# A change to a kernel

A Trainium2 kernel in Tile. Each change is traced through the code before it is run; then its result is given, and at the end why.

## The kernel

This version passes the check below.

~~~python
from contextlib import ExitStack
import concourse.bass as bass
import concourse.tile as tile
from concourse import mybir
from concourse._compat import with_exitstack
from concourse.masks import make_identity
F32 = mybir.dt.float32
BF16 = mybir.dt.bfloat16
I32 = mybir.dt.int32
AF = mybir.ActivationFunctionType
ALU = mybir.AluOpType
AX = mybir.AxisListType
PSUM = bass.MemoryType.PSUM
DRAM = bass.MemoryType.DRAM
P = 128
NEG = -1.0e30
HEADS = 16
HD = 16
SLOT = 32
@with_exitstack
def decoder_layer(
    ctx: ExitStack,
    tc: tile.TileContext,
    x: bass.AP,
    cross: bass.AP,
    pre_w: bass.AP,
    in_wT: bass.AP,
    conv_w: bass.AP,
    conv_b: bass.AP,
    poles: bass.AP,
    resid: bass.AP,
    skip: bass.AP,
    out_wT: bass.AP,
    post_w: bass.AP,
    l1T: bass.AP,
    l2T: bass.AP,
    l3T: bass.AP,
    wq: bass.AP,
    bq: bass.AP,
    wk: bass.AP,
    bk: bass.AP,
    wv: bass.AP,
    bv: bass.AP,
    wcq: bass.AP,
    bcq: bass.AP,
    wck: bass.AP,
    bck: bass.AP,
    wcv: bass.AP,
    bcv: bass.AP,
    wp: bass.AP,
    bp: bass.AP,
    u1: bass.AP,
    v1: bass.AP,
    b1: bass.AP,
    u2: bass.AP,
    v2: bass.AP,
    b2: bass.AP,
    out: bass.AP,
):
    nc = tc.nc
    B, T, D = x.shape
    TC, CC = cross.shape[1:]
    KD = D // P
    NT = T // P
    NZ = 3 * KD
    NS = poles.shape[2]
    FF = l1T.shape[1]
    FT = 112
    NF = FF // FT
    RANK, DFF = v1.shape
    NH = DFF // P
    G = HEADS * SLOT // P
    HPG = HEADS // G
    assert T == 512 and D == 256 and TC == 64 and CC == P and B <= 32 and FF == NF * FT
    turn = [0]
    def evac(dst, src, bias=None):
        turn[0] ^= 1
        if turn[0]:
            if bias is None:
                nc.vector.tensor_copy(dst, src)
            else:
                nc.vector.tensor_scalar(dst, src, bias, None, ALU.add)
        elif bias is None:
            nc.scalar.copy(dst, src)
        else:
            nc.scalar.activation(dst, src, AF.Identity, bias=bias)
    const = ctx.enter_context(tc.tile_pool(name="const", bufs=1))
    dram = ctx.enter_context(tc.tile_pool(name="dram", bufs=1, space=DRAM))
    slabp = ctx.enter_context(tc.tile_pool(name="slab", bufs=1))
    ident = const.tile([P, P], F32, name="ident")
    make_identity(nc, ident)
    identb = const.tile([P, P], BF16, name="identb")
    nc.vector.tensor_copy(identb, ident)
    mask_qk = const.tile([P, P], BF16, name="mask_qk")
    nc.gpsimd.memset(mask_qk, 0.0)
    nc.gpsimd.affine_select(
        out=mask_qk, in_=mask_qk, compare_op=ALU.is_ge, fill=NEG, base=0,
        pattern=[[-1, P]], channel_multiplier=1,
    )
    mask_kq = const.tile([P, P], BF16, name="mask_kq")
    nc.gpsimd.memset(mask_kq, 0.0)
    nc.gpsimd.affine_select(
        out=mask_kq, in_=mask_kq, compare_op=ALU.is_ge, fill=NEG, base=0,
        pattern=[[1, P]], channel_multiplier=-1,
    )
    mhalf = const.tile([P, NT], F32, name="mhalf")
    nc.gpsimd.memset(mhalf, -0.5)
    slab = [slabp.tile([P, KD * T], F32, name=f"slab{b}") for b in range(B)]
    hpad = dram.tile([D, P + T], F32, name="hpad")
    yconv = dram.tile([B, D, T], F32, name="yconv")
    def rsqrt(pool, src, scale, eps):
        t = pool.tile([P, NT], F32, name="rs_t")
        nc.gpsimd.tensor_scalar(t, src, scale, eps, ALU.mult, ALU.add)
        r = pool.tile([P, NT], F32, name="rs_r")
        nc.gpsimd.tensor_tensor(r, t, mhalf, ALU.pow)
        return r
    def rms_scale(pool, src):
        sq = pool.tile([P, NT], F32, name="rms_sq")
        for c in range(NT):
            junk = pool.tile([P, D], F32, name="rms_junk")
            nc.scalar.activation(junk, src[:, c, :], AF.Square, accum_out=sq[:, c : c + 1])
        return rsqrt(pool, sq, 1.0 / D, 1e-6)
    def layernorm(pool, dst, src):
        st = pool.tile([P, NT, 6], F32, name="ln_st")
        mv = pool.tile([P, NT, 2], F32, name="ln_mv")
        for c in range(NT):
            nc.vector.bn_stats(st[:, c, :], src[:, c, :])
            nc.vector.bn_aggr(mv[:, c, :], st[:, c, :])
        r = rsqrt(pool, mv[:, :, 1], 1.0, 1e-5)
        for c in range(NT):
            nc.vector.tensor_scalar(
                dst[:, c, :], src[:, c, :], mv[:, c, 0:1], r[:, c : c + 1], ALU.subtract, ALU.mult
            )
    def to_channels(psum, tag, dst, src):
        for k in range(KD):
            ps = psum.tile([P, T], F32, name="tr", tag=tag)
            for c in range(NT):
                nc.tensor.transpose(ps[:, bass.ts(c, P)], src[:, c, bass.ts(k, P)], ident)
            evac(dst[:, k, :], ps)
    with tc.tile_pool(name="hgen", bufs=2) as hgen:
        steps_i = hgen.tile([P, T], I32, name="steps_i", bufs=1)
        nc.gpsimd.iota(steps_i, pattern=[[-1, T]], base=T - 1, channel_multiplier=0)
        steps = hgen.tile([P, T], F32, name="steps", bufs=1)
        nc.vector.tensor_copy(steps, steps_i)
        lp = hgen.tile([P, KD, NS], F32, name="lp", bufs=1)
        nc.sync.dma_start(out=lp, in_=poles)
        rs = hgen.tile([P, KD, NS], F32, name="rs", bufs=1)
        nc.sync.dma_start(out=rs, in_=resid)
        sk = hgen.tile([P, KD], F32, name="sk", bufs=1)
        nc.sync.dma_start(out=sk, in_=skip)
        for k in range(KD):
            h = hgen.tile([P, P + T], F32, name="h")
            nc.gpsimd.memset(h[:, T:], 0.0)
            for n in range(NS):
                e = hgen.tile([P, T], F32, name="e")
                nc.scalar.activation(e, steps, AF.Exp, scale=lp[:, k, n : n + 1])
                if n == 0:
                    nc.vector.tensor_scalar(h[:, 0:T], e, rs[:, k, n : n + 1], None, ALU.mult)
                else:
                    nc.vector.scalar_tensor_tensor(
                        h[:, 0:T], e, rs[:, k, n : n + 1], h[:, 0:T], ALU.mult, ALU.add
                    )
            nc.vector.tensor_tensor(h[:, T - 1 : T], h[:, T - 1 : T], sk[:, k : k + 1], ALU.add)
            nc.sync.dma_start(out=hpad[bass.ts(k, P), :], in_=h)
    w2a = ExitStack()
    with tc.tile_pool(name="xv", bufs=1) as xvp:
        xv_all = xvp.tile([P, NT * D * B + 32], F32, name="xv_all")
        nc.gpsimd.memset(xv_all[:, NT * D * B :], 0.0)
        xv = xv_all[:, 0 : NT * D * B].rearrange("p (j d b) -> p j d b", j=NT, d=D)
        with tc.tile_pool(name="w1", bufs=1) as wpool, tc.tile_pool(name="p1", bufs=2) as wk1, tc.tile_pool(
            name="ps1", bufs=8, space=PSUM
        ) as ps1:
            inw = wpool.tile([P, KD, 3 * D], F32, name="inw")
            nc.scalar.dma_start(out=inw, in_=in_wT.rearrange("(k p) f -> p k f", p=P))
            prew = wpool.tile([P, KD], F32, name="prew")
            nc.scalar.dma_start(out=prew, in_=pre_w)
            cw = wpool.tile([P, NZ, 3], F32, name="cw")
            nc.scalar.dma_start(out=cw, in_=conv_w)
            cb = wpool.tile([P, NZ], F32, name="cb")
            nc.scalar.dma_start(out=cb, in_=conv_b)
            for k in range(KD):
                nc.vector.tensor_scalar(inw[:, k, :], inw[:, k, :], prew[:, k : k + 1], None, ALU.mult)
            for b in range(B):
                xt = wk1.tile([P, NT, D], F32, name="xt")
                nc.sync.dma_start(out=xt, in_=x[b].rearrange("(c p) d -> p c d", p=P))
                r = rms_scale(wk1, xt)
                for c in range(NT):
                    nc.vector.tensor_scalar(xt[:, c, :], xt[:, c, :], r[:, c : c + 1], None, ALU.mult)
                xnT = wk1.tile([P, KD, T], F32, name="xnT")
                to_channels(ps1, "mm", xnT, xt)
                zs = []
                for m in range(NZ):
                    z = ps1.tile([P, T], F32, name="z", tag="mm")
                    for k in range(KD):
                        nc.tensor.matmul(
                            z, inw[:, k, bass.ts(m, P)], xnT[:, k, :], start=(k == 0), stop=(k == KD - 1)
                        )
                    if m < KD:
                        t = slab[b][:, bass.ts(m, T)]
                    else:
                        t = wk1.tile([P, T], F32, name=f"z{m}")
                    nc.scalar.activation(t, z, AF.Identity, bias=cb[:, m : m + 1], scale=cw[:, m, 2:3])
                    for lag in (1, 2):
                        nc.vector.scalar_tensor_tensor(
                            t[:, lag:], z[:, 0 : T - lag], cw[:, m, 2 - lag : 3 - lag], t[:, lag:],
                            ALU.mult, ALU.add,
                        )
                    zs.append(t)
                for k in range(KD):
                    nc.gpsimd.tensor_tensor(zs[KD + k], zs[KD + k], zs[2 * KD + k], ALU.mult)
                for jp in range(NT // 2):
                    ps = ps1.tile([P, 2, D], F32, name="xvt", tag="mm")
                    for jj in range(2):
                        for k in range(KD):
                            nc.tensor.transpose(
                                ps[:, jj, bass.ts(k, P)], zs[KD + k][:, bass.ts(2 * jp + jj, P)], ident
                            )
                    evac(xv[:, 2 * jp : 2 * jp + 2, :, b], ps)
        w2 = w2a.enter_context(tc.tile_pool(name="w2a", bufs=1, side="right"))
        outw = w2.tile([P, KD, D], F32, name="outw")
        nc.scalar.dma_start(out=outw, in_=out_wT.rearrange("(k p) f -> p k f", p=P))
        postw = w2.tile([P, KD], F32, name="postw")
        nc.scalar.dma_start(out=postw, in_=post_w)
        w_l1 = w2.tile([P, KD, FF], F32, name="w_l1")
        nc.scalar.dma_start(out=w_l1, in_=l1T.rearrange("(k p) f -> p k f", p=P))
        w_l2 = w2.tile([P, KD, FF], F32, name="w_l2")
        nc.scalar.dma_start(out=w_l2, in_=l2T.rearrange("(k p) f -> p k f", p=P))
        w_l3 = w2.tile([FT, NF, D], F32, name="w_l3")
        nc.scalar.dma_start(out=w_l3, in_=l3T.rearrange("(n p) f -> p n f", p=FT))
        for k in range(KD):
            nc.gpsimd.tensor_scalar(w_l1[:, k, :], w_l1[:, k, :], postw[:, k : k + 1], None, ALU.mult)
            nc.gpsimd.tensor_scalar(w_l2[:, k, :], w_l2[:, k, :], postw[:, k : k + 1], None, ALU.mult)
        with tc.tile_pool(name="p2", bufs=4) as wk2, tc.tile_pool(name="ps2", bufs=6, space=PSUM) as ps2:
            for d0 in range(0, D, 4):
                blocks = wk2.tile([P, 4, T], F32, name="blocks")
                hp = hpad[d0 : d0 + 4, :]
                src = bass.AP(hp.tensor, hp.offset, [[1, P], [P + T, 4], [1, T]])
                nc.sync.dma_start(out=blocks, in_=src)
                ps = ps2.tile([P, T], F32, name="yc")
                for j in range(NT):
                    for c in range(4):
                        nc.tensor.matmul(
                            ps[bass.ts(c, 32), 0 : T - j * P],
                            xv_all[:, bass.ds((j * D + d0 + c) * B, 32)],
                            blocks[:, c, j * P :],
                            start=(j == 0), stop=(j == NT - 1),
                        )
                ysb = wk2.tile([P, T], F32, name="ysb")
                nc.vector.tensor_copy(ysb, ps[:, ::-1])
                for c in range(4):
                    nc.scalar.dma_start(out=yconv[:, d0 + c, :], in_=ysb[c * 32 : c * 32 + B, :])
    with tc.tile_pool(name="p3", bufs=2) as wk3, tc.tile_pool(name="ps3", bufs=8, space=PSUM) as ps3:
        for b in range(B):
            yt = wk3.tile([P, KD, T], F32, name="yt")
            nc.sync.dma_start(out=yt, in_=yconv[b].rearrange("(k p) t -> p k t", p=P))
            xt = wk3.tile([P, NT, D], F32, name="xt")
            nc.sync.dma_start(out=xt, in_=x[b].rearrange("(c p) d -> p c d", p=P))
            nc.gpsimd.tensor_tensor(
                yt.rearrange("p k t -> p (k t)"), yt.rearrange("p k t -> p (k t)"), slab[b], ALU.mult
            )
            y1 = wk3.tile([P, NT, D], F32, name="y1")
            for cp in range(NT // 2):
                ps = ps3.tile([P, 2, D], F32, name="o", tag="mm")
                for cc in range(2):
                    for k in range(KD):
                        nc.tensor.matmul(
                            ps[:, cc, :], yt[:, k, bass.ts(2 * cp + cc, P)], outw[:, k, :],
                            start=(k == 0), stop=(k == KD - 1),
                        )
                sl = slice(2 * cp, 2 * cp + 2)
                nc.vector.tensor_tensor(y1[:, sl, :], ps, xt[:, sl, :], ALU.add)
            r = rms_scale(wk3, y1)
            zm = wk3.tile([P, NT, D], F32, name="zm", bufs=1)
            for c in range(NT):
                nc.vector.tensor_scalar(zm[:, c, :], y1[:, c, :], r[:, c : c + 1], None, ALU.mult)
            zmT = wk3.tile([P, KD, T], F32, name="zmT")
            to_channels(ps3, "mm", zmT, zm)
            nc.gpsimd.tensor_tensor(xt, xt, y1, ALU.add)
            gT = wk3.tile([FT, NF, T], F32, name="gT")
            for f in range(NF):
                pa = ps3.tile([FT, T], F32, name="pa", tag="mm")
                pb = ps3.tile([FT, T], F32, name="pb", tag="mm")
                for dst, w in ((pa, w_l1), (pb, w_l2)):
                    for k in range(KD):
                        nc.tensor.matmul(
                            dst, w[:, k, bass.ts(f, FT)], zmT[:, k, :], start=(k == 0), stop=(k == KD - 1)
                        )
                ge = wk3.tile([FT, T], F32, name="ge")
                nc.scalar.activation(ge, pa, AF.Gelu_apprx_tanh)
                nc.vector.tensor_tensor(gT[:, f, :], pb, ge, ALU.mult)
            for cp in range(NT // 2):
                ps = ps3.tile([P, 2, D], F32, name="o3", tag="mm")
                for cc in range(2):
                    for f in range(NF):
                        nc.tensor.matmul(
                            ps[:, cc, :], gT[:, f, bass.ts(2 * cp + cc, P)], w_l3[:, f, :],
                            start=(f == 0), stop=(f == NF - 1),
                        )
                sl = slice(2 * cp, 2 * cp + 2)
                nc.vector.tensor_tensor(xt[:, sl, :], ps, xt[:, sl, :], ALU.add)
            layernorm(wk3, slab[b].rearrange("p (c d) -> p c d", c=NT), xt)
    w2a.close()
    w3 = ctx.enter_context(tc.tile_pool(name="w2b", bufs=1))
    def load(src, shape, name):
        t = w3.tile(shape, F32, name=name)
        nc.scalar.dma_start(out=t, in_=src)
        return t
    def rows(src, name):
        return load(src.rearrange("(k p) f -> p k f", p=P), [P, src.shape[0] // P, src.shape[1]], name)
    wq_s, wk_s, wcq_s, wv_s = rows(wq, "wq_s"), rows(wk, "wk_s"), rows(wcq, "wcq_s"), rows(wv, "wv_s")
    wck_s = load(wck, [CC, HEADS * SLOT], "wck_s")
    wcv_s = load(wcv, [CC, D], "wcv_s")
    wp_s, u1_s, u2_s = rows(wp, "wp_s"), rows(u1, "u1_s"), rows(u2, "u2_s")
    v1_s = load(v1, [RANK, DFF], "v1_s")
    v2_s = w3.tile([RANK + 1, D], F32, name="v2_s")
    nc.scalar.dma_start(out=v2_s[0:RANK, :], in_=v2)
    nc.scalar.dma_start(out=v2_s[RANK : RANK + 1, :], in_=b2)
    b1_s = load(b1, [P, NH], "b1_s")
    bq_s, bk_s = load(bq, [P, G], "bq_s"), load(bk, [P, G], "bk_s")
    bcq_s, bck_s = load(bcq, [P, G], "bcq_s"), load(bck, [P, G], "bck_s")
    bv_s = load(bv.to_broadcast([P, D]), [P, D], "bv_s")
    bcv_s = load(bcv.to_broadcast([P, D]), [P, D], "bcv_s")
    bp_s = load(bp.to_broadcast([P, D]), [P, D], "bp_s")
    v_aug, vc_aug, maxes, q_ones = [], [], [], []
    for n in range(2):
        t = w3.tile([P, NT, HEADS, SLOT], F32, name=f"v_aug{n}")
        nc.gpsimd.memset(t, 0.0)
        nc.gpsimd.memset(t[:, :, :, 0:1], 1.0)
        v_aug.append(t)
        t = w3.tile([P, HEADS // 2, 2, SLOT], F32, name=f"vc_aug{n}")
        nc.gpsimd.memset(t, 0.0)
        nc.gpsimd.memset(t[0:TC, :, 0, 0:1], 1.0)
        nc.gpsimd.memset(t[TC:P, :, 1, 0:1], 1.0)
        vc_aug.append(t)
        t = w3.tile([RANK + 1, T], F32, name=f"q_ones{n}")
        nc.gpsimd.memset(t[RANK : RANK + 1, :], 1.0)
        q_ones.append(t)
    for n in range(4):
        t = w3.tile([P, NT, HPG, SLOT], F32, name=f"maxes{n}")
        nc.gpsimd.memset(t, 0.0)
        maxes.append(t)
    wk4 = ctx.enter_context(tc.tile_pool(name="p4", bufs=2))
    ps4 = ctx.enter_context(tc.tile_pool(name="ps4", bufs=2, space=PSUM))
    scale = 1.0 / float(HD) ** 0.5
    ctxT = w3.tile([CC, B * TC], F32, name="ctxT")
    cflat = cross.rearrange("b k c -> (b k) c")
    for n in range(B * TC // P):
        ct = wk4.tile([P, CC], F32, name="ct")
        nc.sync.dma_start(out=ct, in_=cflat[bass.ts(n, P), :])
        ps = ps4.tile([P, CC], F32, name="ctp", tag="mm")
        nc.tensor.transpose(ps, ct, ident)
        evac(ctxT[:, bass.ts(n, P)], ps)
    nmax = [0]
    def next_maxes():
        nmax[0] = (nmax[0] + 1) % len(maxes)
        return maxes[nmax[0]]
    def with_max(q, mx, name):
        ps = ps4.tile([P, T], F32, name="mxt", tag="mm")
        for i in range(NT):
            nc.tensor.transpose(ps[:, bass.ts(i, P)], mx[:, i, :, :], ident)
        qa = wk4.tile([P, T], F32, name=name)
        nc.vector.tensor_tensor(qa, ps, q, ALU.add)
        return qa
    def normalized(av, dst, name):
        ysb = wk4.tile([P, T], F32, name="ysb")
        evac(ysb, av)
        ps = ps4.tile([P, NT * HPG, SLOT], F32, name="nt", tag="mm")
        for i in range(NT):
            nc.tensor.transpose(ps[:, i * HPG : (i + 1) * HPG, :], ysb[:, bass.ts(i, P)], ident)
        rd = wk4.tile([P, NT * HPG, 1], F32, name="rd")
        nc.vector.reciprocal(rd, ps[:, :, 0:1])
        nc.vector.tensor_tensor(
            dst,
            ps[:, :, 1 : 1 + HD].rearrange("p (i r) d -> p i r d", i=NT),
            rd.to_broadcast([P, NT * HPG, HD]).rearrange("p (i r) d -> p i r d", i=NT),
            ALU.mult,
        )
    def attention(b, xT, ytok):
        va, vc = v_aug[b % 2], vc_aug[b % 2]
        for jp in range(NT // 2):
            ps = ps4.tile([P, 2, D], F32, name="v", tag="mm")
            for jj in range(2):
                for k in range(KD):
                    nc.tensor.matmul(
                        ps[:, jj, :], xT[:, k, bass.ts(2 * jp + jj, P)], wv_s[:, k, :],
                        start=(k == 0), stop=(k == KD - 1),
                    )
            for jj in range(2):
                nc.vector.tensor_tensor(
                    va[:, 2 * jp + jj, :, 1 : 1 + HD],
                    ps[:, jj, :].rearrange("p (h d) -> p h d", h=HEADS),
                    bv_s.rearrange("p (h d) -> p h d", h=HEADS),
                    ALU.add,
                )
        ctb = ctxT[:, bass.ts(b, TC)]
        ps = ps4.tile([P, G, TC], F32, name="kc", tag="mm")
        for g in range(G):
            nc.tensor.matmul(ps[:, g, :], wck_s[:, bass.ts(g, P)], ctb, start=True, stop=True)
        kc = wk4.tile([P, G, TC], F32, name="kc_s")
        for g in range(G):
            evac(kc[:, g, :], ps[:, g, :], bck_s[:, g : g + 1])
        ps = ps4.tile([P, D], F32, name="vc", tag="mm")
        for half in range(2):
            part = slice(half * TC, (half + 1) * TC)
            nc.tensor.matmul(ps[part, :], ctb, wcv_s, start=True, stop=True)
            nc.vector.tensor_tensor(
                vc[part, :, half, 1 : 1 + HD],
                ps[part, :].rearrange("p (h e d) -> p h e d", e=2, d=HD)[:, :, half, :],
                bcv_s[part, :].rearrange("p (h e d) -> p h e d", e=2, d=HD)[:, :, half, :],
                ALU.add,
            )
        def scores(g):
            qkc = []
            for w, bias, name in ((wq_s, bq_s, "q"), (wk_s, bk_s, "k"), (wcq_s, bcq_s, "cq")):
                ps = ps4.tile([P, T], F32, name="qp", tag="mm")
                for k in range(KD):
                    nc.tensor.matmul(
                        ps, w[:, k, bass.ts(g, P)], xT[:, k, :], start=(k == 0), stop=(k == KD - 1)
                    )
                t = wk4.tile([P, T], F32, name=name)
                evac(t, ps, bias[:, g : g + 1])
                qkc.append(t)
            q, kk, cq = qkc
            mx, mxc = next_maxes(), next_maxes()
            for rp in range(HPG // 2):
                for i in range(NT):
                    n = (i + 1) * P
                    sc = ps4.tile([P, 2, T], F32, name="sa", tag="sc")
                    for rr in range(2):
                        hd = bass.ts(2 * rp + rr, SLOT)
                        nc.tensor.matmul(
                            sc[:, rr, 0:n], q[hd, bass.ts(i, P)], kk[hd, 0:n], start=True, stop=False
                        )
                        nc.tensor.matmul(sc[:, rr, i * P : n], identb, mask_qk, start=False, stop=True)
                    nc.vector.tensor_reduce(
                        mx[:, i, 2 * rp : 2 * rp + 2, 0:1], sc[:, :, 0:n], AX.X, ALU.max, negate=True
                    )
                sc = ps4.tile([P, 2, NT, P], F32, name="ca", tag="sc")
                for i in range(NT):
                    for rr in range(2):
                        hd = bass.ts(2 * rp + rr, SLOT)
                        nc.tensor.matmul(
                            sc[:, rr, i, 0:TC], cq[hd, bass.ts(i, P)], kc[hd, g, :], start=True, stop=True
                        )
                for rr in range(2):
                    nc.vector.tensor_reduce(
                        mxc[:, :, 2 * rp + rr, 0:1], sc[:, rr, :, 0:TC], AX.X, ALU.max, negate=True
                    )
            qa = with_max(q, mx, "qa")
            cqa = with_max(cq, mxc, "cqa")
            return kk, qa, cqa
        def sums(g, kk, qa, cqa):
            av = ps4.tile([P, T], F32, name="av", tag="av")
            for rp in range(HPG // 2):
                for j in range(NT):
                    n = T - j * P
                    sc = ps4.tile([P, 2, T], F32, name="sb", tag="sc")
                    for rr in range(2):
                        hd = bass.ts(2 * rp + rr, SLOT)
                        nc.tensor.matmul(
                            sc[:, rr, 0:n], kk[hd, bass.ts(j, P)], qa[hd, j * P :], start=True, stop=False
                        )
                        nc.tensor.matmul(sc[:, rr, 0:P], identb, mask_kq, start=False, stop=True)
                    ex = wk4.tile([P, 2, T], F32, name="ex", tag="ex", bufs=4)
                    nc.scalar.activation(ex[:, :, 0:n], sc[:, :, 0:n], AF.Exp, scale=scale)
                    for rr in range(2):
                        r = 2 * rp + rr
                        nc.tensor.matmul(
                            av[bass.ts(r, SLOT), j * P :], va[:, j, g * HPG + r, :], ex[:, rr, 0:n],
                            start=(j == 0), stop=(j == NT - 1),
                        )
            normalized(av, ytok[:, :, g * HPG : (g + 1) * HPG, :], "s")
            sc = ps4.tile([P, 2, T], F32, name="cb", tag="sc")
            for rp in range(HPG // 2):
                for rr in range(2):
                    hd = bass.ts(2 * rp + rr, SLOT)
                    nc.tensor.matmul(
                        sc[rr * TC : (rr + 1) * TC, rp, :], kc[hd, g, :], cqa[hd, :], start=True, stop=True
                    )
            ex = wk4.tile([P, 2, T], F32, name="cex", tag="ex", bufs=4)
            nc.scalar.activation(ex, sc, AF.Exp, scale=scale)
            av = ps4.tile([P, T], F32, name="cav", tag="av")
            for rp in range(HPG // 2):
                nc.tensor.matmul(
                    av[bass.ts(rp, 2 * SLOT), :], vc[:, g * HPG // 2 + rp, :, :], ex[:, rp, :],
                    start=True, stop=True,
                )
            yc = wk4.tile([P, NT, HPG, HD], F32, name="yc")
            normalized(av, yc, "c")
            yg = ytok[:, :, g * HPG : (g + 1) * HPG, :]
            nc.gpsimd.tensor_tensor(yg, yg, yc, ALU.add)
        ready = scores(0)
        for g in range(G):
            after = scores(g + 1) if g + 1 < G else None
            sums(g, *ready)
            ready = after
    def ffn(b, xT, res):
        ps = ps4.tile([RANK, T], F32, name="pt", tag="mm")
        for k in range(KD):
            nc.tensor.matmul(ps, u1_s[:, k, :], xT[:, k, :], start=(k == 0), stop=(k == KD - 1))
        pT = wk4.tile([RANK, T], F32, name="pT", bufs=1)
        evac(pT, ps)
        acc = ps4.tile([RANK, T], F32, name="qacc", tag="av")
        for f in range(NH):
            ps = ps4.tile([P, T], F32, name="hp", tag="mm")
            nc.tensor.matmul(ps, v1_s[:, bass.ts(f, P)], pT, start=True, stop=True)
            hT = wk4.tile([P, T], F32, name="hT")
            nc.scalar.activation(hT, ps, AF.Gelu_apprx_tanh, bias=b1_s[:, f : f + 1])
            nc.tensor.matmul(acc, u2_s[:, f, :], hT, start=(f == 0), stop=(f == NH - 1))
        qT = q_ones[b % 2]
        evac(qT[0:RANK, :], acc)
        for cp in range(NT // 2):
            ps = ps4.tile([P, 2, D], F32, name="of", tag="mm")
            for cc in range(2):
                nc.tensor.matmul(ps[:, cc, :], qT[:, bass.ts(2 * cp + cc, P)], v2_s, start=True, stop=True)
            sl = slice(2 * cp, 2 * cp + 2)
            nc.vector.tensor_tensor(res[:, sl, :], ps, res[:, sl, :], ALU.add)
    for b in range(B):
        res = slab[b].rearrange("p (c d) -> p c d", c=NT)
        xT = wk4.tile([P, KD, T], F32, name="xT", tag="xT", bufs=3)
        to_channels(ps4, "mm", xT, res)
        for c in range(NT):
            nc.gpsimd.tensor_tensor(res[:, c, :], res[:, c, :], bp_s, ALU.add)
        ytok = wk4.tile([P, NT, HEADS, HD], F32, name="ytok")
        attention(b, xT, ytok)
        yT = wk4.tile([P, KD, T], F32, name="yT", tag="xT", bufs=3)
        to_channels(ps4, "mm", yT, ytok.rearrange("p c h d -> p c (h d)"))
        for cp in range(NT // 2):
            ps = ps4.tile([P, 2, D], F32, name="oa", tag="mm")
            for cc in range(2):
                for k in range(KD):
                    nc.tensor.matmul(
                        ps[:, cc, :], yT[:, k, bass.ts(2 * cp + cc, P)], wp_s[:, k, :],
                        start=(k == 0), stop=(k == KD - 1),
                    )
            sl = slice(2 * cp, 2 * cp + 2)
            nc.vector.tensor_tensor(res[:, sl, :], ps, res[:, sl, :], ALU.add)
        layernorm(wk4, res, res)
        x2T = wk4.tile([P, KD, T], F32, name="x2T", tag="xT", bufs=3)
        to_channels(ps4, "mm", x2T, res)
        ffn(b, x2T, res)
        layernorm(wk4, res, res)
        nc.sync.dma_start(out=out[b].rearrange("(c p) d -> p c d", p=P), in_=res)
def _columns(a, n):
    return a.reshape(n, -1).T
def _slots(a, first=0.0):
    import numpy as np
    lead = a.shape[:-1]
    out = np.zeros((*lead, HEADS, SLOT), a.dtype)
    out[..., 0] = first
    out[..., 1 : 1 + HD] = a.reshape(*lead, HEADS, HD)
    return out.reshape(*lead, HEADS * SLOT)
def kernel(**inputs):
    import numpy as np
    import concourse.bacc as bacc
    from concourse.bass_utils import run_bass_kernel_spmd
    a = {k: np.asarray(v) for k, v in inputs.items()}
    at = {k[len("L0_attn_"):]: v for k, v in a.items() if k.startswith("L0_attn_")}
    xa = {k[len("L0_xattn_"):]: v for k, v in a.items() if k.startswith("L0_xattn_")}
    ff = {k[len("L0_ffn_"):]: v for k, v in a.items() if k.startswith("L0_ffn_")}
    x = a["x"]
    kd = x.shape[2] // P
    g = HEADS * SLOT // P
    def by_channel(v):
        return v.reshape(kd, P, -1).transpose(1, 0, 2)
    args = [
        ("x", x),
        ("ctx", a["ctx_512"]),
        ("pre_w", _columns(at["pre_norm_w"], kd)),
        ("in_wT", at["in_proj_w"].T),
        ("conv_w", at["short_w"].reshape(3 * kd, P, 3).transpose(1, 0, 2)),
        ("conv_b", _columns(at["short_b"], 3 * kd)),
        ("poles", by_channel(at["log_poles"])),
        ("resid", by_channel(at["residues"])),
        ("skip", _columns(at["D_skip"], kd)),
        ("out_wT", at["out_proj_w"].T),
        ("post_w", _columns(at["post_norm_w"], kd)),
        ("l1T", at["l1_w"].T),
        ("l2T", at["l2_w"].T),
        ("l3T", at["l3_w"].T),
        ("wq", _slots(xa["Wq"])),
        ("bq", _columns(_slots(xa["bq"]), g)),
        ("wk", _slots(xa["Wk"])),
        ("bk", _columns(_slots(xa["bk"], 1.0), g)),
        ("wv", xa["Wv"]),
        ("bv", xa["bv"][None]),
        ("wcq", _slots(xa["Wcq"])),
        ("bcq", _columns(_slots(xa["bcq"]), g)),
        ("wck", _slots(xa["Wck"])),
        ("bck", _columns(_slots(xa["bck"], 1.0), g)),
        ("wcv", xa["Wcv"]),
        ("bcv", xa["bcv"][None]),
        ("wp", xa["Wp"]),
        ("bp", xa["bp"][None]),
        ("u1", ff["U1"]),
        ("v1", ff["V1"]),
        ("b1", _columns(ff["b1"], ff["b1"].shape[0] // P)),
        ("u2", ff["U2"]),
        ("v2", ff["V2"]),
        ("b2", ff["b2"][None]),
    ]
    nc = bacc.Bacc("TRN2", target_bir_lowering=False, num_devices=1)
    arrays, aps = {}, []
    for name, v in args:
        v = np.ascontiguousarray(v)
        arrays[f"in_{name}"] = v
        aps.append(nc.dram_tensor(f"in_{name}", v.shape, mybir.dt.from_np(v.dtype), kind="ExternalInput").ap())
    aps.append(nc.dram_tensor("out_0", x.shape, F32, kind="ExternalOutput").ap())
    with tile.TileContext(nc) as tc:
        decoder_layer(tc, *aps)
    r = run_bass_kernel_spmd(nc, [arrays], core_ids=[0])
    return r.results[0]["out_0"]
~~~

## The check

Each version is built for the chip and then run in the instruction-level simulator with its race detector on. The run must end, and the outputs must be finite and agree with the reference within bounds. A version can fail by a data race, a semaphore race, a deadlock, NaN or inf, wrong values, a read of memory that it has not written, or a refusal by the build. The simulator fills memory that was never written with NaN and refuses most reads of bytes that still belong to an earlier tile. Tile gives a tile its slot at its first write; tiles of one tag take their slots in the order in which the code first writes them, while other ready work may be reordered; a deadlock over slots is found when the kernel is built. The race detector takes semaphore waits and drains, with what follows from them, as order. Queue order serves between TensorE's matmuls and transposes, except in the row-tile case below; on another engine it does not order a compute instruction's write after an earlier compute instruction's read, whatever the distance. It also counts as data races, when nothing orders them, two engines on one PSUM bank and 32-partition quadrant, reads included; two matmuls from different row tiles of one tiling mode into one bank and quadrant; and two Pool instructions in which different Q7 cores both read or both write the same 16 partitions, the cores being counted from each operand's start partition. A wait on an engine's compute instruction covers its earlier compute instructions. Most reads of SBUF or PSUM bytes last written under another tensor's name are refused, padding included.

## Change 1, to the kernel above

~~~diff
--- before.py
+++ after.py
@@ -321,12 +321,15 @@
     bv_s = load(bv.to_broadcast([P, D]), [P, D], "bv_s")
     bcv_s = load(bcv.to_broadcast([P, D]), [P, D], "bcv_s")
     bp_s = load(bp.to_broadcast([P, D]), [P, D], "bp_s")
-    v_aug, vc_aug, maxes, q_ones = [], [], [], []
+    v_aug, kc_diag, vc_aug, maxes, q_ones = [], [], [], [], []
     for n in range(2):
         t = w3.tile([P, NT, HEADS, SLOT], F32, name=f"v_aug{n}")
         nc.gpsimd.memset(t, 0.0)
         nc.gpsimd.memset(t[:, :, :, 0:1], 1.0)
         v_aug.append(t)
+        t = w3.tile([P, G, HPG, TC], F32, name=f"kc_diag{n}")
+        nc.gpsimd.memset(t, 0.0)
+        kc_diag.append(t)
         t = w3.tile([P, HEADS // 2, 2, SLOT], F32, name=f"vc_aug{n}")
         nc.gpsimd.memset(t, 0.0)
         nc.gpsimd.memset(t[0:TC, :, 0, 0:1], 1.0)
@@ -335,7 +338,7 @@
         t = w3.tile([RANK + 1, T], F32, name=f"q_ones{n}")
         nc.gpsimd.memset(t[RANK : RANK + 1, :], 1.0)
         q_ones.append(t)
-    for n in range(4):
+    for n in range(3):
         t = w3.tile([P, NT, HPG, SLOT], F32, name=f"maxes{n}")
         nc.gpsimd.memset(t, 0.0)
         maxes.append(t)
@@ -361,7 +364,7 @@
         qa = wk4.tile([P, T], F32, name=name)
         nc.vector.tensor_tensor(qa, ps, q, ALU.add)
         return qa
-    def normalized(av, dst, name):
+    def normalized(av, dst):
         ysb = wk4.tile([P, T], F32, name="ysb")
         evac(ysb, av)
         ps = ps4.tile([P, NT * HPG, SLOT], F32, name="nt", tag="mm")
@@ -376,7 +379,7 @@
             ALU.mult,
         )
     def attention(b, xT, ytok):
-        va, vc = v_aug[b % 2], vc_aug[b % 2]
+        va, kc, vc = v_aug[b % 2], kc_diag[b % 2], vc_aug[b % 2]
         for jp in range(NT // 2):
             ps = ps4.tile([P, 2, D], F32, name="v", tag="mm")
             for jj in range(2):
@@ -396,9 +399,11 @@
         ps = ps4.tile([P, G, TC], F32, name="kc", tag="mm")
         for g in range(G):
             nc.tensor.matmul(ps[:, g, :], wck_s[:, bass.ts(g, P)], ctb, start=True, stop=True)
-        kc = wk4.tile([P, G, TC], F32, name="kc_s")
-        for g in range(G):
-            evac(kc[:, g, :], ps[:, g, :], bck_s[:, g : g + 1])
+        for r in range(HPG):
+            hd = bass.ts(r, SLOT)
+            nc.vector.tensor_tensor(
+                kc[hd, :, r, :], ps[hd, :, :], bck_s[hd, :].unsqueeze(2).to_broadcast([SLOT, G, TC]), ALU.add
+            )
         ps = ps4.tile([P, D], F32, name="vc", tag="mm")
         for half in range(2):
             part = slice(half * TC, (half + 1) * TC)
@@ -431,21 +436,15 @@
                         nc.tensor.matmul(
                             sc[:, rr, 0:n], q[hd, bass.ts(i, P)], kk[hd, 0:n], start=True, stop=False
                         )
+                    for rr in range(2):
                         nc.tensor.matmul(sc[:, rr, i * P : n], identb, mask_qk, start=False, stop=True)
                     nc.vector.tensor_reduce(
                         mx[:, i, 2 * rp : 2 * rp + 2, 0:1], sc[:, :, 0:n], AX.X, ALU.max, negate=True
                     )
-                sc = ps4.tile([P, 2, NT, P], F32, name="ca", tag="sc")
-                for i in range(NT):
-                    for rr in range(2):
-                        hd = bass.ts(2 * rp + rr, SLOT)
-                        nc.tensor.matmul(
-                            sc[:, rr, i, 0:TC], cq[hd, bass.ts(i, P)], kc[hd, g, :], start=True, stop=True
-                        )
-                for rr in range(2):
-                    nc.vector.tensor_reduce(
-                        mxc[:, :, 2 * rp + rr, 0:1], sc[:, rr, :, 0:TC], AX.X, ALU.max, negate=True
-                    )
+            sc = ps4.tile([P, NT, HPG, TC], F32, name="ca", tag="sc")
+            for i in range(NT):
+                nc.tensor.matmul(sc[:, i, :, :], cq[:, bass.ts(i, P)], kc[:, g, :, :], start=True, stop=True)
+            nc.vector.tensor_reduce(mxc[:, :, :, 0:1], sc, AX.X, ALU.max, negate=True)
             qa = with_max(q, mx, "qa")
             cqa = with_max(cq, mxc, "cqa")
             return kk, qa, cqa
@@ -460,6 +459,7 @@
                         nc.tensor.matmul(
                             sc[:, rr, 0:n], kk[hd, bass.ts(j, P)], qa[hd, j * P :], start=True, stop=False
                         )
+                    for rr in range(2):
                         nc.tensor.matmul(sc[:, rr, 0:P], identb, mask_kq, start=False, stop=True)
                     ex = wk4.tile([P, 2, T], F32, name="ex", tag="ex", bufs=4)
                     nc.scalar.activation(ex[:, :, 0:n], sc[:, :, 0:n], AF.Exp, scale=scale)
@@ -469,14 +469,12 @@
                             av[bass.ts(r, SLOT), j * P :], va[:, j, g * HPG + r, :], ex[:, rr, 0:n],
                             start=(j == 0), stop=(j == NT - 1),
                         )
-            normalized(av, ytok[:, :, g * HPG : (g + 1) * HPG, :], "s")
+            normalized(av, ytok[:, :, g * HPG : (g + 1) * HPG, :])
             sc = ps4.tile([P, 2, T], F32, name="cb", tag="sc")
             for rp in range(HPG // 2):
-                for rr in range(2):
-                    hd = bass.ts(2 * rp + rr, SLOT)
-                    nc.tensor.matmul(
-                        sc[rr * TC : (rr + 1) * TC, rp, :], kc[hd, g, :], cqa[hd, :], start=True, stop=True
-                    )
+                nc.tensor.matmul(
+                    sc[:, rp, :], kc[:, g, 2 * rp : 2 * rp + 2, :], cqa, start=True, stop=True
+                )
             ex = wk4.tile([P, 2, T], F32, name="cex", tag="ex", bufs=4)
             nc.scalar.activation(ex, sc, AF.Exp, scale=scale)
             av = ps4.tile([P, T], F32, name="cav", tag="av")
@@ -486,7 +484,7 @@
                     start=True, stop=True,
                 )
             yc = wk4.tile([P, NT, HPG, HD], F32, name="yc")
-            normalized(av, yc, "c")
+            normalized(av, yc)
             yg = ytok[:, :, g * HPG : (g + 1) * HPG, :]
             nc.gpsimd.tensor_tensor(yg, yg, yc, ALU.add)
         ready = scores(0)
~~~

### Trace

1. The diff in order:
- The list line gains `kc_diag`. Two SBUF tiles `[P, G, HPG, TC]` are added in pool `w2b`, zeroed by Pool.
- `maxes` drops from 4 to 3 tiles.
- `normalized` loses an argument, and both callers are changed to match.
- `attention` takes `kc` from `kc_diag[b % 2]`.
- The `kc` evacuation (4 `evac` calls into the `kc_s` tile) becomes 4 VectorE `tensor_tensor` calls by head.
- In `scores` the mask matmuls move into a second `rr` loop.
- The cross-score block becomes one tile `[P, NT, HPG, TC]`, 4 matmuls and one reduce.
- In `sums` the mask matmuls move likewise, and the cross scores become one matmul per `rp`.

2. Constants: `G = 16*32//128 = 4`, `HPG = 4`, `SLOT = 32`, `TC = 64`, `NT = 4`. A `kc_diag` tile is 4·4·64·4 = 4096 B per partition.

3. Who writes all of `kc_diag` before a matmul reads 128 partitions of it? `nc.gpsimd.memset(t, 0.0)` covers every byte. The loop then writes `kc[hd, :, r, :]`: r=0 fills partitions 0-31, column block 0; r=1 fills 32-63, block 1; r=3 fills 96-127, block 3. Off-diagonal blocks are never written again and stay zero. For b=2 the same diagonal blocks of tile 0 are overwritten, so no stale block remains. The tile is allocated once, so reads and writes keep one name. Tile tracks Pool memset → VectorE write → TensorE read, and the b=2 write waits for the b=0 readers.

4. Are the new VectorE operands legal? Output is `[32, 4, 64]` in SBUF with row steps 256 and 1. The first input `ps[hd, :, :]` is `[32, 4, 64]` in PSUM. The second is `bck_s[hd, :].unsqueeze(2).to_broadcast([SLOT, G, TC])`, shape `[32, 4, 1]` broadcast to 64, in SBUF. Only one tensor input is from PSUM, which the Trainium skill's PSUM page allows. All three start on partition 32r. `bck_s` is loaded `[P, G]`, so column g carries the bias formerly taken as `bck_s[:, g : g + 1]`. The values match the old ones.

5. Does the sum over 128 partitions mix heads? In `scores`, the result at column (r, key) sums cq[p]·kc[p, r, key]. Only partitions 32r..32r+31 are nonzero in block r, so head r alone contributes. The rest is zero times finite `cq` (padding weights and biases are zero). Equal to the old K=32 product.

6. PSUM for `ca`: 4·4·64·4 = 4096 B, two banks, as every "sc" tile has. `sc[:, i, :, :]` is 256 fp32 = 1 KiB: i=0 at byte 0 and i=1 at 1024 of bank 0; i=2 and 3 in bank 1. No output straddles a bank. Does `start=True` at i=1 harm i=0? The skill's PSUM page says `first_mm` clears bits, not data, and each of these matmuls is a complete group, so i=0 stands. All use the full array rows, so no row-tile pairing arises.

7. The reduce: input `[P, 4, 4, 64]`, output `mxc[:, :, :, 0:1]` = `[P, 4, 4, 1]`, steps 128 and 32. Three free dimensions fit, the axis is the innermost one, and every byte of `sc` was written by the four matmuls. Negated maxima land at (i, r), where the old loops put them.

8. Three `maxes`: call 1 takes indices 1, 2; call 2 takes 0, 1; call 3 takes 2, 0. A call's two tiles always differ. Is tile 1 overwritten in call 2 while call 1's `with_max` still transposes it? In call 1 those transposes are written before call 2's reduce, so Tile makes the write wait on the read. Can that wait close a cycle? Call 1's transposes need only an "mm" slot and call 1's own reduces, all earlier in the code. Each use rewrites column 0 for all i and all r; columns 1-31 remain zero.

9. Mask order: the old sequence was q0, mask0, q1, mask1; the new one is q0, q1, mask0, mask1. q0 goes to `sc[:, 0, 0:n]`, bank 0, and q1 to bank 1 (T fp32 = 2 KiB). The two row tiles therefore hit different banks. Does q1's `start=True` clear q0's bits? It clears only bank 1. mask0 follows into bank 0 with `start=False`; at i=0 it covers columns 0-127, and at i=3 columns 384-511, all inside q0's 0:n, so it adds. mask0 uses all 128 rows, a different tiling mode from q0's 32-row tile, and TensorE matmuls finish in program order per the skill's TensorE page. In `sums`, n runs 512 down to 128, always covering `0:P`; the same result.

10. `cb`: stationary `kc[:, g, 2 * rp : 2 * rp + 2, :]` is `[128, 2, 64]`, 128 columns; output partition = rr·64 + key, the old placement. Moving `cqa` is `[128, 512]`. The slot-0 entry of `kc` is 1 (bias lead 1.0) and `cqa` slot 0 carries -max, so the shift survives. rp=0 and 1 occupy separate banks, and `AF.Exp` reads all written bytes.

11. Waits removed with `kc_s`: its rotating slots go; the persistent tiles in step 3 carry tracked dependencies instead. Four removed `evac` calls leave the alternation parity unchanged.

12. Space: +8192 (kc_diag) − 2048 (maxes) − 2048 (`kc_s`, two slots of 1024) = +4096 B. B, RANK and DFF are not printed. Trying B=16, RANK=64, DFF=1024: slab 65536, const about 1300, `w2b` about 73350, `p4` about 71200, total about 211400 B against about 208 KiB. That fits narrowly, and a fourth `maxes` tile would exceed it. Those sizes are assumed, so a build refusal over space cannot be excluded.

13. Forecast: no race, stale read or wrong index was found. The riskiest new access is the 128-partition read of `kc_diag`, closed by `nc.gpsimd.memset(t, 0.0)`. The remaining doubt is the space total, with unprinted sizes. A pass is expected.

Verdict before the run: it passes the check (chance of passing: 87 in 100).

### Result

The version passed the check.

## Why change 1 passed

A near version was refused by the build:

~~~text
ValueError: Not enough space for pool "p4" with 69.5 kb per partition, max_allocated=0 in MemoryType.SB. There was 68.90625 kb per partition left
  Pool allocated at kernel.py:345
  line 608, in kernel: decoder_layer(tc, *aps)
~~~

From that version to this one:

~~~diff
--- before.py
+++ after.py
@@ -339,5 +339,5 @@
         nc.gpsimd.memset(t[RANK : RANK + 1, :], 1.0)
         q_ones.append(t)
-    for n in range(4):
+    for n in range(3):
         t = w3.tile([P, NT, HPG, SLOT], F32, name=f"maxes{n}")
         nc.gpsimd.memset(t, 0.0)
~~~

Space was the tightest place. `kc_diag` adds two tiles of 4·4·64·4 = 4096 B per partition, 8192 B in all, while dropping the two `kc_s` slots returns 2048 B.

The near version kept `for n in range(4):`. Its message says pool "p4" needs 69.5 KiB with 68.90625 KiB left, a shortfall of 608 B. One `maxes` tile `[P, NT, HPG, SLOT]` is 4·4·32·4 = 2048 B, so `for n in range(3):` turns that shortfall into 1440 B spare. The deciding rule is the build's space check, shown by the message.

Three tiles suffice because `next_maxes` wraps on `len(maxes)` and hands each `scores` call two different tiles: 1,2, then 0,1, then 2,0. Tile 1 returns in the second call, after the first call's `with_max` transposes in code order, so Tile orders the new reduce behind those reads. Column 0 is rewritten for every i and r.

The 128-row products need zeros off the diagonal. `nc.gpsimd.memset(t, 0.0)` supplies them, and `kc[hd, :, r, :]` writes only the diagonal blocks.

On a chip. No chip run of this version is shown, and a pass in the simulator leaves that open.

The trace in hindsight. The forecast was right. Step 12 took up the space question without settling it, and step 8 decided the reuse of three tiles. Step 12 rests on guessed sizes (B=16, RANK=64, DFF=1024), and said so. Its total of about 211400 B leaves about 1400 B under about 212800 B; the message's 68.90625 KiB, plus the 2 KiB of the dropped `maxes` tile, less 69.5 KiB, gives 1440 B. Its words that a fourth `maxes` tile "would exceed it" match the refusal. The pass settles the doubt left in steps 12 and 13 about a build refusal.

To carry over. When a change adds persistent tiles and shortens a rotating list to pay for them, add up the pool bytes, then check by hand that the shorter rotation gives distinct tiles per use and that every reused position is rewritten after its earlier reads.
